# A change to a kernel

A Trainium2 kernel in raw Bass. Each change is traced through the code before it is run; then its result is given, and at the end why.

## The inputs

From the reference program:

~~~python
kernel_name = 'mk_seq_postln_d2_jaxref_r4_781a82'
~~~

The reference program's inputs, by name, type and shape:

~~~text
L0_attn_x: float32 [8, 512, 256]
L0_attn_in_proj_w: float32 [1024, 256]
L0_attn_conv_w: float32 [512, 1, 4]
L0_attn_conv_b: float32 [512]
L0_attn_x_proj_w: float32 [257, 512]
L0_attn_dt_proj_w: float32 [512, 1]
L0_attn_dt_proj_b: float32 [512]
L0_attn_A_log: float32 [1, 128]
L0_attn_norm_w: float32 [512]
L0_attn_out_proj_w: float32 [256, 512]
L0_ffn_w1_w: float32 [1024, 256]
L0_ffn_w1_s: float32 [1024]
L0_ffn_w2_w: float32 [1024, 256]
L0_ffn_w2_s: float32 [1024]
L0_ffn_h1_w: float32 [1024, 1024]
L0_ffn_h1_s: float32 [1024]
L0_ffn_h2_w: float32 [1024, 1024]
L0_ffn_h2_s: float32 [1024]
L0_ffn_w3_w: float32 [256, 1024]
L0_ffn_w3_s: float32 [256]
L1_attn_w_qkv: float32 [768, 256]
L1_attn_w_swiglu: float32 [512, 256]
L1_attn_w_out: float32 [256, 256]
L1_ffn_gate_w: float32 [256, 8]
L1_ffn_fc_w: float32 [8, 256, 1024]
L1_ffn_proj_w: float32 [8, 1024, 256]
~~~

## The kernel

This version passes the check below. Parts that the changes do not touch are left out, as marked.

~~~python
from contextlib import ExitStack
import concourse.bass as bass
from concourse import mybir
import numpy as np
F32 = mybir.dt.float32
BF16 = mybir.dt.bfloat16
U32 = mybir.dt.uint32
ALU = mybir.AluOpType
ACT = mybir.ActivationFunctionType
AX = mybir.AxisListType.X
P = 128
BATCH, SEQ, DIM = 8, 512, 256
INNER = 512
# ... lines 14 to 16 left out
EXPERTS = 8
TT = SEQ // P
# ... lines 19 to 23 left out
BLK = 32
# ... lines 25 to 30 left out
NORMS = 3
TILES = BATCH * TT
JOB = 256
# ... lines 34 to 39 stand in the diff
FIRST = 1
def hold(eng, passed):
    eng.sem_inc(passed, 1)
BY_DVE = (0, 1)
BY_PE = (2, 3)
def project_phase(nc, bank, d, used):
    with ExitStack() as ctx:
        def sb(name, shape, dt=F32):
            return ctx.enter_context(nc.sbuf_tensor(name, shape, dt))
# ... lines 49 to 52 left out
        def sem(name):
            counts.append(dma_sem(name))
            return counts[-1]
# ... lines 56 to 77 left out
        w_in = dma_sem("p_w_in")
        x_in = [dma_sem(f"p_x_in{q}") for q in range(2)]
# ... lines 80 to 110 left out
        def _(sp):
            for q in counts:
                sp.sem_inc(q, FIRST)
            for dst, src in ((wx, "wxT"), (cw, "conv_w"), (cb, "conv_b"), (ident, "ident"), (wbc, "wbcT"),
                             (dtw, "dt_w"), (dtb, "dt_b")):
                sp.dma_start(dst[:], d[src]).then_inc(wx_in if src == "wxT" else w_in, 16)
            def part_of(c, s):
                for key, cols in (("V_SEQ", slice(V_COL, B_COL)), ("B_SEQ", slice(B_COL, DT_COL)),
                                  ("DTD_SEQ", slice(DT_COL, CUT))):
                    sp.dma_start(d[key][c, s], part[:, s % 2, c, :, cols]).then_inc(part_out[s % 2], 16)
# ... lines 121 to 147 left out
        def _(pool):
            for s in range(BATCH):
                if s > 1:
                    pool.wait_ge(xi_ps, FIRST + (s - 1) * KI)
                pool.dma_start(xT[:, s % 2], d["xT"][s]).then_inc(x_in[s % 2], 16)
# ... lines 153 to 282 left out
        def _(dve):
# ... lines 284 to 329 left out
            def steps(s):
# ... lines 331 to 336 left out
                dve.scalar_tensor_tensor(out=val[:, s % 2, :, DT_COL:], in0=pre[:], scalar=0.0, in1=lnw[:],
                                         op0=ALU.max, op1=ALU.add).then_inc(val_ok, 1)
# ... lines 339 to 361 left out
LANES = 4
HALVES = BATCH // LANES
PAIR = 2
GROUPS = BATCH // PAIR
CHUNK = 64
CHUNKS = SEQ // CHUNK
HALF_STEPS = HALVES * CHUNK
SLOTS = GROUPS * CHUNK
STEPS = 4
ROW_BLOCKS = CHUNK // STEPS
YBLK = 16
RUNS = BATCH * (CHUNK + 1)
YBLKS = CHUNK // YBLK
DIAG = 8
RING = 4
BUFS = 2
# ... lines 378 to 408 left out
ORDER = sorted(USED_AT, key=lambda p: USED_AT[p])
# ... lines 410 to 418 left out
LATE = ("qk", "v", "swi", "wout")
# ... lines 420 to 423 left out
FULL = tuple(sorted(UNITS, key=lambda u: FIRST_USE[u]))
SHORT = tuple(n for n in FULL if n not in LATE)
TAIL = ("wz", "qk", "wo", "v", "w1a", "w2a", "w1b", "w2b", "swi", "wout", *(f"h1{j}" for j in range(KH)),
# ... lines 427 to 449 left out
QK_SQ_AT = {7: (0,), 8: (1,), 9: (2,), 10: (3,)}
QK_UNIT_AT = {12: ((0, 1), (1, 1)), 13: ((2, 1), (3, 1)), 14: ((0, 0), (1, 0)), 15: ((2, 0), (3, 0))}
NORM_0_AT = {17: (0,), 18: (1, 2, 3)}
NORM_2_AT = {106: (0,), 108: (1, 2, 3)}
LATER = 3
STORE_AT = (OUT_AT[1] + 16) // 2
DONE_AT = {u: USED_AT[p][1] // 2 for u, p in UNIT_OF.items()}
def share(slots, n, count):
    at, per = slots.index(n), count // len(slots)
    return range(at * per, (at + 1) * per)
def freed_by(product, i):
    if product == "swi":
        return ("sg_free", KD, i) if i < KD else ("hh_ok", KD, i - KD)
    return (*FREED_BY[product], i)
def place(m, name):
    if isinstance(m, int) and m == 0:
        at = SHORT.index(name)
        return at % WRING, at // WRING + 1
    if isinstance(m, int) and m == CHUNKS:
        at = LATE.index(name)
    elif isinstance(m, int) and m == CHUNKS - 1:
        at = TAIL.index(name)
    else:
        at = FULL.index(name)
    return at % WRING, len(SHORT) // WRING + (m - 1) * (len(FULL) // WRING) + at // WRING + 1
def stream_phase(nc, bank, d, used):
    with ExitStack() as ctx:
        def sb(name, shape, dt=F32):
            return ctx.enter_context(nc.sbuf_tensor(name, shape, dt))
        def sem(name):
            used.append(nc.alloc_semaphore(name))
            return used[-1]
# ... lines 482 to 521 left out
        tiles = (lambda a: a.rearrange("p (b g t) -> p b g t", b=TT, g=BATCH))
        tiles_by_batch = (lambda a: a.rearrange("p (b g t) -> p g b t", b=TT, g=BATCH))
        w_in = sem("s_w_in")
# ... lines 525 to 528 left out
        in_v = [[sem(f"s_in_v{r}{f}") for f in range(HALVES)] for r in range(BUFS)]
        in_b = [[sem(f"s_in_b{r}{f}") for f in range(HALVES)] for r in range(BUFS)]
# ... lines 531 to 535 left out
        pool_kept = sem("s_pool_kept")
        dve_kept = sem("s_dve_kept")
        h_ok = sem("s_h_ok")
# ... lines 539 to 545 stand in the diff
        k_in = sem("m_k_in")
        set_ok = sem("m_set_ok")
        const_ok = sem("m_const_ok")
# ... lines 549 to 551 left out
        DMA_SEMS = "xT_in x_in out_dma".split()
# ... lines 553 to 558 left out
        def S(name, m=""):
# ... lines 560 to 563 left out
        def _(sp):
            def row_block(j, buf, lanes):
                if 0 in lanes:
                    sp.wait_ge(x_ps, (j + 1) * (GROUPS * STEPS))
                    hold(sp, sp_passed)
                    sp.wait_ge(e_ps, (j + 1) * (HALVES * STEPS))
# ... lines 570 to 573 left out
                for s in lanes:
                    q, hf = 32 * (s % LANES), s // LANES
                    sp.dma_start(vrow[q:q + PAIRS, buf, hf], d["V_STEPS"][s, :, j].partition_broadcast(PARTS)).then_inc(in_v[buf][hf], 16)
                    sp.dma_start(brow[q:q + PAIRS, buf, hf], d["B_STEPS"][s, :, j].unsqueeze(1).broadcast_to([PARTS, PARTS, STEPS * STATE])).then_inc(in_b[buf][hf], 16)
            def dt_rows(k, slot):
                sp.wait_ge(pool_kept, 2 * k + 2)
                hold(sp, sp_passed)
                sp.dma_start(decay[:, slot].rearrange("p l d -> p (l d)"), d["DTP_HALF"][k].partition_broadcast(P)
                             ).then_inc(in_dt[slot], 16)
# ... lines 583 to 607 left out
            def weights(m, name, before):
# ... lines 609 to 611 left out
                slot, _ = place(m, name)
                src = d["w3s"][("w3a", "w3b").index(name)] if name in ("w3a", "w3b") else d["units"][UNITS.index(name)]
                sp.dma_start(w[:, slot], src).then_inc(in_w[slot], 16)
# ... lines 615 to 619 left out
            def chunk_x(m):
# ... lines 621 to 623 left out
                sp.dma_start(xa[:], d["x_chunk"][m]).then_inc(S("x_in"), 16)
# ... lines 625 to 645 left out
            def body(c, m, last):
                for k in range(HALF_STEPS):
                    if not (last and k + RING >= HALF_STEPS):
                        dt_rows(c * HALF_STEPS + k + RING, k % RING)
                    j, r = (k - 2) // (HALVES * STEPS) + 1, (k - 2) % (HALVES * STEPS)
                    if k >= 2 and r < 4 and not (last and j == ROW_BLOCKS):
# ... lines 652 to 660 stand in the diff
                        sp.wait_ge(w3_out, 32)
                        for i in range(WRING):
                            weights(0, SHORT[i], None)
# ... lines 664 to 672 left out
            sp.dma_start(unit[:], d["unit"]).then_inc(w_in, 16)
            sp.dma_start(a_log[:], d["A_log"]).then_inc(w_in, 16)
# ... lines 675 to 688 left out
            for c in range(2, CHUNKS - 1):
                body(c, c - 1, False)
            body(CHUNKS - 1, CHUNKS - 2, True)
            end = CHUNKS - 1
# ... lines 693 to 695 left out
                    store(end - 1)
                    stored(end - 1)
            for i in range(WRING):
# ... lines 699 to 705 stand in the diff
            pe.sem_inc(x_ps, X_CREDIT)
            pe.sem_inc(e_ps, E_CREDIT)
            pe.wait_ge(w_in, 32)
            def x_outer(c, n):
                t, g = n // GROUPS, n % GROUPS
                buf, hf, at = t // STEPS % BUFS, g // 2, t % STEPS
                if at == 0 and g % 2 == 0:
                    pe.wait_ge(in_v[buf][hf], (c * (ROW_BLOCKS // BUFS) + t // (STEPS * BUFS) + 1) * LANE_IN)
                    hold(pe, pe_passed)
                    pe.wait_ge(in_b[buf][hf], (c * (ROW_BLOCKS // BUFS) + t // (STEPS * BUFS) + 1) * LANE_IN)
# ... lines 716 to 723 left out
            def e_rows(c, k):
                t, hf = k // HALVES, k % HALVES
                buf = t // STEPS % BUFS
                if t % STEPS == 0 and hf == 0:
                    pe.wait_ge(in_e[buf], (c * (ROW_BLOCKS // BUFS) + t // (STEPS * BUFS) + 1) * HALVES * 16)
# ... lines 729 to 732 left out
            def contract(c, k):
# ... lines 734 to 738 left out
                at = t % YBLK
# ... lines 740 to 744 left out
            def loaded(m, name):
                slot, count = place(m, name)
                pe.wait_ge(in_w[slot], 16 * count)
            def bank_read(m, product, i, attn):
                at = ORDER.index((product, i)) - 1
                while not attn and ORDER[at][0] in OF_ATTENTION:
                    at -= 1
                before, j = ORDER[at]
# ... lines 753 to 757 left out
            def z(m, i, tail):
                if i == 0:
                    loaded(m, "wz")
                    pe.wait_ge(S("xT_in"), 16 * (m + 1))
                    if tail:
                        pe.wait_ge(h_ok, GROUPS + CHUNKS * SLOTS)
                        pe.wait_ge(S("x2_ok"), FIRST + m * 2)
                slot, _ = place(m, "wz")
# ... lines 766 to 776 left out
            def project(m, pair, i, tail):
# ... lines 778 to 780 left out
                slot, _ = place(m, "wo")
# ... lines 782 to 794 left out
            def gate(m, j, tail):
# ... lines 796 to 803 left out
                slot, _ = place(m, "w1a" if j < 4 else "w1b")
# ... lines 805 to 809 left out
            def up(m, j, tail):
                if j % 4 == 0:
                    loaded(m, "w2a" if j < 4 else "w2b")
                slot, _ = place(m, "w2a" if j < 4 else "w2b")
# ... lines 814 to 818 left out
            def hidden_1(m, j, ks, tail):
# ... lines 820 to 825 left out
                slot, _ = place(m, f"h1{j}")
# ... lines 827 to 831 left out
            def hidden_2(m, j, ks, tail):
# ... lines 833 to 838 left out
                slot, _ = place(m, f"h2{j}")
# ... lines 840 to 844 left out
            def mlp_out(m, pair, i, ks, tail):
# ... lines 846 to 850 left out
                for k in ks:
                    slot, _ = place(m, "w3a" if k < 4 else "w3b")
# ... lines 853 to 867 left out
            def q_and_k(m, i, tail):
# ... lines 869 to 873 left out
                slot, _ = place(m + 1, "qk")
# ... lines 875 to 892 left out
            def values(m, c, tail):
# ... lines 894 to 897 left out
                slot, _ = place(m + 1, "v")
# ... lines 899 to 903 left out
            def swiglu(m, i, tail):
# ... lines 905 to 911 left out
                slot, _ = place(m + 1, "swi")
# ... lines 913 to 918 left out
            def attended(m, pair, tail):
# ... lines 920 to 922 left out
                slot, _ = place(m + 1, "wout")
# ... lines 924 to 930 left out
            def mix(m, n, attn):
# ... lines 932 to 981 left out
                for pair in range(2):
                    if n == W3_AT[pair][0]:
                        bank_read(m, "w3", pair, attn)
                    if n in W3_AT[pair]:
                        at = W3_AT[pair].index(n)
# ... lines 987 to 1058 left out
        def _(act):
# ... lines 1060 to 1067 left out
            def diagonals(c, group):
                act.wait_ge(c_in, 16 * (c + 1))
                for hf in range(HALVES):
                    at = group % 2 * DIAG * (BLK + 1) + hf * YBLK
# ... lines 1072 to 1259 left out
            def body(c, m, last):
                attn = m is not None and not (isinstance(m, int) and m == 0)
                for k in range(HALF_STEPS):
# ... lines 1263 to 1271 left out
                    if k % (HALVES * DIAG) == 4:
                        group = k // (HALVES * DIAG) + 1
# ... lines 1274 to 1387 left out
        def _(dve):
# ... lines 1389 to 1407 left out
            def add(c, n):
# ... lines 1409 to 1436 left out
            def flat(t, pair):
# ... lines 1438 to 1611 left out
LEAD = 4
XS = 4
def expert_phase(nc, bank, d, out):
    with ExitStack() as ctx:
        def sb(name, shape, dt=F32):
            return ctx.enter_context(nc.sbuf_tensor(name, shape, dt))
# ... lines 1618 to 1624 stand in the diff
        fc = sb("e_fc", [P, 2, KD * HID])
        pj = sb("e_pj", [P, 2, KH * DIM])
        xs = sb("e_xs", [P, XS, JT, DIM])
        cT = sb("e_cT", [P, 2, KD, SEQ])
        hid = sb("e_hid", [P, 2, KH, JOB])
        made = sb("e_made", [P, 2, JT, DIM])
        top = sb("e_top", [P, 2, TILES, EXPERTS])
        ex = sb("e_ex", [P, TILES, EXPERTS])
        at = sb("e_at", [P, TILES, EXPERTS], U32)
        atf = sb("e_atf", [P, TILES, EXPERTS])
# ... lines 1635 to 1641 stand in the diff
        slotf = sb("e_slotf", [P, 2, TILES])
        slot = sb("e_slot", [P, 2, TILES], U32)
        whose = sb("e_whose", [P, JOBS])
        rows = sb("e_rows", [P, JOBS], U32)
        st = sb("e_st", [P, TILES, 6])
        mv = sb("e_mv", [P, TILES, 2])
        rstd = sb("e_rstd", [P, TILES])
        eps = sb("e_eps", [P, 1])
        w_in = sem("e_w_in")
# ... lines 1651 to 1659 stand in the diff
        xs_in = [sem(f"e_xs_in{k}") for k in range(XS)]
        fc_in = [sem(f"e_fc_in{k}") for k in range(2)]
        pj_in = [sem(f"e_pj_in{k}") for k in range(2)]
        T_ps, T_a, T_v = sem("e_T_ps"), sem("e_T_a"), sem("e_T_v")
        up_ps, up_ok, down_ps, made_ok = sem("e_up_ps"), sem("e_up_ok"), sem("e_down_ps"), sem("e_made_ok")
        made_out, made_free, sp_passed = sem("e_made_out"), sem("e_made_free"), sem("e_sp_passed")
        got_in = [sem(f"e_got_in{s}") for s in range(BATCH)]
        sum1, sum2, st_ok, mv_ok, ln_l, ln_ok, y_ok = (sem("e_" + n) for n in ("sum1", "sum2", "st_ok", "mv_ok", "ln_l",
                                                                              "ln_ok", "y_ok"))
        out_dma = sem("e_out_dma")
        NW = len(names)
        T0, D0 = 6, 4
# ... lines 1672 to 1686 stand in the diff
                sp.wait_ge(made_out, 16 * (j + 1))
# ... lines 1688 to 1697 stand in the diff
            for s in range(BATCH):
                sp.wait_ge(y_ok, (s + 1) * TT)
                sp.dma_start(out[s], got[:, 0, s * TT:(s + 1) * TT]).then_inc(out_dma, 16)
            sp.wait_ge(out_dma, 16 * BATCH)
        @block.gpsimd
        def _(pool):
            pool.memset(eps[:], LN_EPS).then_inc(eps_ok, 1)
            def fetch(j):
                if j >= 2:
                    pool.wait_ge(up_ps, LEAD + (j - 1) * (KH // 2))
                pool.indirect_dma_start(fc[:, j % 2], None, d["FC_ROWS"],
                                        bass.IndirectOffsetOnAxis(ap=rows[:, j:j + 1], axis=0)).then_inc(fc_in[j % 2], 16)
                if j >= 2:
# ... lines 1711 to 1728 stand in the diff
                    pool.indirect_dma_start(got[:, k, c], None, d["EXPERT_OUT"],
                                            bass.IndirectOffsetOnAxis(ap=slot[:, k, c:c + 1], axis=0)
                                            ).then_inc(got_in[c // TT], 16)
        @block.tensor
        def _(pe):
            for q in (T_ps, up_ps, down_ps):
                pe.sem_inc(q, LEAD)
            def product(dst, lhs, rhs, n):
                for k in range(n):
                    mm = pe.matmul(dst, lhs(k), rhs(k), start=(k == 0), stop=(k == n - 1))
                return mm
            def logits(s):
                pe.wait_ge(turn_a, s + 1)
                pe.wait_ge(turn_v, s + 1)
                for i in range(TT):
                    cols = slice((s * TT + i) * EXPERTS, (s * TT + i + 1) * EXPERTS)
# ... lines 1745 to 1752 stand in the diff
                    pe.wait_ge(turn_v, s - 1)
                for k in range(KD):
                    for i in range(TT):
# ... lines 1756 to 1771 stand in the diff
                    for i in range(JT):
                        mm = pe.transpose(bank[:, T0 + k, i * P:(i + 1) * P], xs[:, j % XS, i, k * P:(k + 1) * P],
                                          w["ident"][:])
                mm.then_inc(T_ps, 1)
            def up(j, r, n):
                pe.wait_ge(fc_in[r], 16 * (n + 1))
                pe.wait_ge(T_a, LEAD + j + 1)
                pe.wait_ge(T_v, LEAD + j + 1)
                for m in range(KH):
                    if m % 2 == 0:
                        pe.wait_ge(up_ok, LEAD + j * (KH // 2) + m // 2 + 1 - 4)
# ... lines 1783 to 1787 left out
            def down(j, r, n):
                pe.wait_ge(pj_in[r], 16 * (n + 1))
                pe.wait_ge(up_ok, LEAD + (j + 1) * (KH // 2))
                pe.wait_ge(made_ok, LEAD + j + 1 - 2)
                for i in range(JT):
                    mm = product(bank[:, D0 + r, i * DIM:(i + 1) * DIM],
                                 lambda k: hid[:, r, k, i * P:(i + 1) * P],
                                 lambda k: pj[:, r, k * DIM:(k + 1) * DIM], KH)
# ... lines 1796 to 1798 left out
            for j in range(1, RUN):
# ... lines 1800 to 1802 left out
            down(RUN - 1, (RUN - 1) % 2, (RUN - 1) // 2)
        @block.scalar
# ... lines 1805 to 1817 stand in the diff
                act.activation(cT[:, 0, 0, 0:JOB], bank[:, T0, 0:JOB], ACT.Copy).then_inc(T_a, 1)
            def gelu(j, r):
                act.wait_ge(down_ps, LEAD + j - 1)
                for m in range(KH // 2):
                    act.wait_ge(up_ps, LEAD + j * (KH // 2) + m + 1)
# ... lines 1823 to 1826 left out
            for j in range(1, RUN):
# ... lines 1828 to 1830 left out
            for s in range(BATCH):
                tiles = slice(s * TT, (s + 1) * TT)
                act.wait_ge(mv_ok, (s + 1) * TT)
                act.activation(rstd[:, tiles], mv[:, tiles, 1], ACT.Ln, bias=eps[:, 0:1]).then_inc(ln_l, 1)
                act.wait_ge(ln_l, s + 1)
                act.activation(rstd[:, tiles], rstd[:, tiles], ACT.Exp, scale=-0.5).then_inc(ln_ok, 1)
        @block.vector
# ... lines 1838 to 1886 stand in the diff
                                   ).then_inc(jobs_ok, 1)
            dve.wait_ge(jobs_ok, MOST + 1)
            dve.tensor_tensor(jobs[:, 2], jobs[:, 1], jobs[:, 0], ALU.subtract).then_inc(jobs_ok, 1)
            dve.tensor_scalar(whose[:], w["job"][:], jobs[:, 1, 0:1], None, ALU.is_ge).then_inc(whose_ok, 1)
            for e in range(1, EXPERTS):
                dve.wait_ge(whose_ok, e)
                dve.scalar_tensor_tensor(out=whose[:], in0=w["job"][:], scalar=jobs[:, 1, e:e + 1], in1=whose[:],
                                         op0=ALU.is_ge, op1=ALU.add).then_inc(whose_ok, 1)
            dve.wait_ge(whose_ok, EXPERTS)
# ... lines 1896 to 1914 stand in the diff
            dve.wait_ge(share_ok, 1)
            dve.reciprocal(share[:, 1], share[:, 0]).then_inc(share_ok, 1)
            dve.wait_ge(share_ok, 2)
            dve.tensor_tensor(share[:, 2], first, share[:, 1], ALU.mult).then_inc(share_ok, 1)
            dve.tensor_tensor(share[:, 3], second, share[:, 1], ALU.mult).then_inc(share_ok, 1)
            def turned(j):
                dve.wait_ge(T_ps, LEAD + j + 1)
                dve.tensor_copy(cT[:, 0, 1, 0:JOB], bank[:, T0 + 1, 0:JOB]).then_inc(T_v, 1)
            def result(j, r):
                dve.wait_ge(made_free, LEAD + j)
                dve.wait_ge(down_ps, LEAD + j + 1)
# ... lines 1926 to 1933 left out
            for s in range(BATCH):
                mine = range(s * TT, (s + 1) * TT)
                dve.wait_ge(got_in[s], 16 * 2 * TT)
                for c in mine:
                    dve.scalar_tensor_tensor(out=x[:, c], in0=got[:, 0, c], scalar=share[:, 2, c:c + 1],
                                             in1=x[:, c], op0=ALU.mult, op1=ALU.add).then_inc(sum1, 1)
                for c in mine:
                    dve.wait_ge(sum1, c + 1)
                    dve.scalar_tensor_tensor(out=x[:, c], in0=got[:, 1, c], scalar=share[:, 3, c:c + 1],
                                             in1=x[:, c], op0=ALU.mult, op1=ALU.add).then_inc(sum2, 1)
# ... lines 1944 to 1951 left out
                for c in mine:
                    dve.tensor_scalar(got[:, 0, c], x[:, c], mv[:, c, 0:1], rstd[:, c:c + 1],
                                      ALU.subtract, ALU.mult).then_inc(y_ok, 1)
def block_kernel(nc, d, out):
    with ExitStack() as ctx:
        bank = ctx.enter_context(nc.psum_tensor("bank", [P, 8, BANK], F32))
# ... lines 1958 to 1962 left out
        c_ = nc.dram_tensor("c_cols", (BATCH * STATE, SEQ), F32, kind="Internal").ap()
# ... lines 1964 to 1970 left out
        d["V_STEPS"] = v.rearrange("(c s n t) d -> s c n (t d)", c=PARTS, s=BATCH, t=STEPS)
        d["B_STEPS"] = b_.rearrange("(c s n t) d -> s c n (t d)", c=PARTS, s=BATCH, t=STEPS)
# ... lines 1973 to 1985 stand in the diff
        for phase in (project_phase, stream_phase):
            used = []
# ... lines 1988 to 1991 left out
def kernel(**inputs):
    import concourse.bacc as _bacc
    from concourse.bass_utils import run_bass_kernel_spmd as _run
    g = {k: np.asarray(v) for k, v in inputs.items()}
    def tall(a):
        return a.reshape(a.shape[0] // P, P, -1).transpose(1, 0, 2)
    def row(a):
        return np.broadcast_to(a.reshape(1, -1), (P, a.size))
# ... lines 2000 to 2002 left out
    w_in = g["L0_attn_in_proj_w"]
# ... lines 2004 to 2008 left out
    parts = {"wz": tall(w_in[INNER:].T), "qk": qkv[:, :, 0:2 * DIM], "v": qkv[:, :, 2 * DIM:],
# ... lines 2010 to 2019 left out
    arrays = {
# ... lines 2021 to 2023 left out
        "xT": x.transpose(0, 2, 1).reshape(BATCH, KD, P, SEQ).transpose(0, 2, 1, 3),
        "x_tiles": x.reshape(BATCH, TT, P, DIM).transpose(0, 2, 1, 3),
        "wxT": tall(w_in[:INNER].T), "wbcT": tall(xp.T),
        "conv_w": tall(g["L0_attn_conv_w"][:, 0]), "conv_b": col(g["L0_attn_conv_b"]),
        "dt_w": row(g["L0_attn_dt_proj_w"]), "dt_b": row(g["L0_attn_dt_proj_b"]),
        "A_log": g["L0_attn_A_log"].T, "norm_w": col(g["L0_attn_norm_w"]),
        "s1": col(g["L0_ffn_w1_s"]), "s2": col(g["L0_ffn_w2_s"]), "sh1": col(g["L0_ffn_h1_s"]),
        "sh2": col(g["L0_ffn_h2_s"]), "s3": row(g["L0_ffn_w3_s"]),
        "gate": tall(g["L1_ffn_gate_w"]),
        "fc": np.stack([tall(a) for a in g["L1_ffn_fc_w"]]), "pj": np.stack([tall(a) for a in g["L1_ffn_proj_w"]]),
# ... lines 2034 to 2040 stand in the diff
    nc = _bacc.Bacc("TRN2", target_bir_lowering=False, num_devices=1)
    d, feed = {}, {}
    for k, a in arrays.items():
        a = np.ascontiguousarray(a)
        feed[f"in_{k}"] = a
        d[k] = nc.dram_tensor(f"in_{k}", a.shape, mybir.dt.from_np(a.dtype), kind="ExternalInput").ap()
    out = nc.dram_tensor("out", (BATCH, P, TT, DIM), F32, kind="ExternalOutput").ap()
# ... lines 2048 to 2051 left out
~~~

## The check

Each version is built for the chip and then run in the instruction-level simulator with its race detector on. The run must end, and the outputs must be finite and agree with the reference within bounds. A version can fail by a data race, a semaphore race, a deadlock, NaN or inf, wrong values, a read of memory that it has not written, or a refusal by the build. The simulator fills memory that was never written with NaN and refuses most reads of bytes that still belong to an earlier tile.

## Change 1, to the kernel above

~~~diff
--- before.py
+++ after.py
@@ -34,6 +34,7 @@
 JT = JOB // P
 JOBS = 2 * BATCH * SEQ // JOB + EXPERTS
 MOST = BATCH * SEQ // JOB
+REGION = BATCH * SEQ
 RUN = JOBS - 1
 LN_EPS = 1e-5
 RMS_EPS = 1.1920929e-07
@@ -539,7 +540,6 @@
         diag_ok = sem("s_diag_ok")
         read_ok = sem("s_read_ok")
         y_cp = sem("s_y_cp")
-        filled = sem("s_filled")
         pe_passed = sem("s_pe_passed")
         sp_passed = sem("s_sp_passed")
         in_w = [sem(f"m_in_w{r}") for r in range(WRING)]
@@ -652,9 +652,6 @@
                         row_block(c * ROW_BLOCKS + j, j % BUFS, (2 * r, 2 * r + 1))
                     if k == 104 and not last:
                         c_cols(c + 1)
-                    if k % (HALVES * STEPS) == 0:
-                        sp.dma_start(d["SLOTS_FILL"][c * ROW_BLOCKS + k // (HALVES * STEPS)], d["x_rows"]
-                                     ).then_inc(filled, 16)
                     if m is None and k == 8:
                         fold_out()
                     if m is None and k == 24:
@@ -699,7 +696,6 @@
                 weights(CHUNKS, LATE[i], (end, TAIL[i - WRING]))
             store(end)
             stored(end)
-            sp.wait_ge(filled, 16 * ROW_BLOCKS * CHUNKS)
         @block.tensor
         def _(pe):
             pe.sem_inc(read_ok, READ_CREDIT)
@@ -1618,7 +1614,7 @@
         def sem(name):
             return ctx.enter_context(nc.semaphore(name))
         names = {"gate": [P, KD, EXPERTS], "ident": [P, P], "lane": [P, TILES * EXPERTS], "before": [P, P],
-                 "ones": [P, P], "fresh": [P, EXPERTS * TILES], "job": [P, JOBS], "pcol": [P, 1]}
+                 "ones": [P, P], "job": [P, JOBS], "pcol": [P, 1]}
         w = {k: sb("e_" + k, shape) for k, shape in names.items()}
         x = sb("e_x", [P, TILES, DIM])
         got = sb("e_got", [P, 2, TILES, DIM])
@@ -1635,7 +1631,18 @@
         pick = sb("e_pick", [P, 2, TILES, EXPERTS])
         both = sb("e_both", [P, TILES, EXPERTS])
         share = sb("e_share", [P, 4, TILES])
-        count = sb("e_count", [P, 3, EXPERTS, TILES])
+        cum = sb("e_cum", [P, TILES + 1, EXPERTS])
+        region = sb("e_region", [P, EXPERTS])
+        total = sb("e_total", [P, EXPERTS])
+        more = sb("e_more", [P, EXPERTS - 1])
+        moved = sb("e_moved", [P, EXPERTS])
+        slotd = sb("e_slotd", [P, 2, TILES])
+        slot_in = sb("e_slot_in", [P, 2, TILES], U32)
+        parts = sb("e_parts", [P, 2, EXPERTS - 1, JOBS])
+        of_job = sb("e_of_job", [P, 2, JOBS])
+        first_row = sb("e_first_row", [P, JOBS])
+        row_of = sb("e_row_of", [P, JT, JOBS])
+        source = sb("e_source", [P, JT, JOBS], U32)
         jobs = sb("e_jobs", [P, 3, EXPERTS])
         place = sb("e_place", [P, TILES, EXPERTS])
         placed = sb("e_placed", [P, 2, TILES, EXPERTS])
@@ -1651,9 +1658,12 @@
         x_in = [sem(f"e_x_in{s}") for s in range(BATCH)]
         turn_ps, turn_a, turn_v, lg_ps = sem("e_turn_ps"), sem("e_turn_a"), sem("e_turn_v"), sem("e_lg_ps")
         top_l, shifted, ex_ok, top_e, at_ok = (sem("e_" + n) for n in ("top_l", "shifted", "ex_ok", "top_e", "at_ok"))
-        atf_ok, pick_ok, both_ok, cnt_ps = (sem("e_" + n) for n in ("atf_ok", "pick_ok", "both_ok", "cnt_ps"))
-        cnt_ok, run_ok, jobs_ok, whose_ok, rows_ok = (sem("e_" + n) for n in ("cnt_ok", "run_ok", "jobs_ok",
-                                                                            "whose_ok", "rows_ok"))
+        atf_ok, pick_ok, both_ok, place_ps = (sem("e_" + n) for n in ("atf_ok", "pick_ok", "both_ok", "place_ps"))
+        cum_ok, total_ps, jobs_ok, whose_ok, rows_ok = (sem("e_" + n) for n in ("cum_ok", "total_ps", "jobs_ok",
+                                                                              "whose_ok", "rows_ok"))
+        region_ok, total_ok, in_ok, moved_ok = (sem("e_" + n) for n in ("region_ok", "total_ok", "in_ok", "moved_ok"))
+        parts_ok, of_job_ok, row_ok, source_ok = (sem("e_" + n) for n in ("parts_ok", "of_job_ok", "row_ok", "source_ok"))
+        headed = sem("e_headed")
         place_ok, placed_ok, slotf_ok, slot_ok, share_ok = (sem("e_" + n) for n in ("place_ok", "placed_ok", "slotf_ok",
                                                                                   "slot_ok", "share_ok"))
         scattered, all_out, eps_ok = sem("e_scattered"), sem("e_all_out"), sem("e_eps_ok")
@@ -1672,15 +1682,13 @@
         block = ctx.enter_context(nc.Block())
         @block.sync
         def _(sp):
+            sp.dma_start(d["REGION_HEADS"], d["x_rows"]).then_inc(headed, 16)
             for k in names:
                 sp.dma_start(w[k][:], d[k]).then_inc(w_in, 16)
             for s in range(BATCH):
                 sp.dma_start(x[:, s * TT:(s + 1) * TT], d["MIXED"][s]).then_inc(x_in[s], 16)
             sp.sem_inc(made_free, LEAD)
             sp.dma_start(made[:, 0, 0, 0:1], d["pcol"]).then_inc(made_out, 16)
-            sp.wait_ge(scattered, 16 * 2 * TILES)
-            for j in range(XS):
-                sp.dma_start(xs[:, j], d["SLOT_TILES"][j]).then_inc(xs_in[j], 16)
             def store(j, slot_):
                 sp.wait_ge(made_ok, LEAD + j + 1)
                 hold(sp, sp_passed)
@@ -1688,10 +1696,6 @@
                 sp.sem_inc(made_free, 1)
                 sp.dma_start(d["EXPERT_OUT_TILES"][j], made[:, slot_]).then_inc(made_out, 16)
             for j in range(RUN):
-                if j + XS < RUN:
-                    sp.wait_ge(T_ps, LEAD + j + 1)
-                    hold(sp, sp_passed)
-                    sp.dma_start(xs[:, j % XS], d["SLOT_TILES"][j + XS]).then_inc(xs_in[j % XS], 16)
                 store(j, j % 2)
             sp.wait_ge(made_out, 16 * (RUN + 1))
             sp.sem_inc(all_out, 1)
@@ -1711,18 +1715,33 @@
                     pool.wait_ge(down_ps, LEAD + j - 1)
                 pool.indirect_dma_start(pj[:, j % 2], None, d["PJ_ROWS"],
                                         bass.IndirectOffsetOnAxis(ap=rows[:, j:j + 1], axis=0)).then_inc(pj_in[j % 2], 16)
+            def tokens(j):
+                if j >= XS:
+                    pool.wait_ge(T_ps, LEAD + j - XS + 1)
+                for i in range(JT):
+                    pool.indirect_dma_start(xs[:, j % XS, i], None, d["SLOTS"],
+                                            bass.IndirectOffsetOnAxis(ap=source[:, i, j:j + 1], axis=0)
+                                            ).then_inc(xs_in[j % XS], 16)
+            pool.wait_ge(headed, 16)
+            for s in range(BATCH):
+                pool.wait_ge(x_in[s], 16)
+                pool.wait_ge(in_ok, s + 1)
+                for c in range(s * TT, (s + 1) * TT):
+                    for k in range(2):
+                        pool.indirect_dma_start(d["SLOTS"], bass.IndirectOffsetOnAxis(ap=slot_in[:, k, c:c + 1], axis=0),
+                                                x[:, c], None).then_inc(scattered, 16)
             pool.wait_ge(rows_ok, 1)
             for j in range(2):
                 fetch(j)
-            for s in range(BATCH):
-                pool.wait_ge(x_in[s], 16)
-            pool.wait_ge(slot_ok, 1)
-            for c in range(TILES):
-                for k in range(2):
-                    pool.indirect_dma_start(d["SLOTS"], bass.IndirectOffsetOnAxis(ap=slot[:, k, c:c + 1], axis=0),
-                                            x[:, c], None).then_inc(scattered, 16)
+            pool.wait_ge(source_ok, 1)
+            pool.wait_ge(scattered, 16 * 2 * TILES)
+            for j in range(XS):
+                tokens(j)
             for j in range(2, RUN):
                 fetch(j)
+                if j + 2 >= XS and j + 2 < RUN:
+                    tokens(j + 2)
+            pool.wait_ge(slot_ok, 1)
             pool.wait_ge(all_out, 1)
             for c in range(TILES):
                 for k in range(2):
@@ -1745,8 +1764,7 @@
                     mm = product(bank[:, 4, cols], lambda k: cT[:, s % 2, k, i * P:(i + 1) * P],
                                  lambda k: w["gate"][:, k], KD)
                 mm.then_inc(lg_ps, 1)
-            pe.wait_ge(w_in, 16 * NW)
-            for s in range(BATCH):
+            def turned_x(s):
                 pe.wait_ge(x_in[s], 16)
                 if s >= 2:
                     pe.wait_ge(turn_a, s - 1)
@@ -1756,16 +1774,29 @@
                         mm = pe.transpose(bank[:, s % 2 * KD + k, i * P:(i + 1) * P],
                                           x[:, s * TT + i, k * P:(k + 1) * P], w["ident"][:])
                 mm.then_inc(turn_ps, 1)
-                if s:
+            def ranks(s):
+                tiles = slice(s * TT, (s + 1) * TT)
+                cols = slice(s * TT * EXPERTS, (s + 1) * TT * EXPERTS)
+                pe.wait_ge(both_ok, s + 1)
+                pe.matmul(bank[:, 5, cols], w["before"][:], both[:, tiles].rearrange("p c e -> p (c e)"),
+                          start=True, stop=False)
+                pe.wait_ge(cum_ok, (s + 1) * TT)
+                pe.matmul(bank[:, 5, cols], w["ones"][:], cum[:, tiles].rearrange("p c e -> p (c e)"),
+                          start=False, stop=True).then_inc(place_ps, 1)
+            pe.wait_ge(w_in, 16 * NW)
+            for s in range(BATCH + 2):
+                if s < BATCH:
+                    turned_x(s)
+                if 1 <= s <= BATCH:
                     logits(s - 1)
-            logits(BATCH - 1)
-            pe.wait_ge(both_ok, 1)
-            flat = both[:].rearrange("p c e -> p (c e)")
-            pe.matmul(bank[:, 5, 0:TILES * EXPERTS], w["before"][:], flat, start=True, stop=True).then_inc(cnt_ps, 1)
-            pe.matmul(bank[:, 6, 0:TILES * EXPERTS], w["ones"][:], flat, start=True, stop=True).then_inc(cnt_ps, 1)
-            pe.wait_ge(place_ok, 2)
+                if s >= 2:
+                    ranks(s - 2)
+            pe.wait_ge(cum_ok, TILES + 1)
+            pe.matmul(bank[:, 6, 0:EXPERTS], w["ones"][:], cum[:, TILES], start=True, stop=True).then_inc(total_ps, 1)
+            pe.wait_ge(in_ok, BATCH)
+            pe.wait_ge(total_ok, 1)
             def turn(j):
-                pe.wait_ge(xs_in[j % XS], 16 * (j // XS + 1))
+                pe.wait_ge(xs_in[j % XS], 16 * JT * (j // XS + 1))
                 pe.wait_ge(T_a, LEAD + j)
                 pe.wait_ge(T_v, LEAD + j)
                 for k in range(KD):
@@ -1805,13 +1836,17 @@
         def _(act):
             for q in (T_a, up_ok):
                 act.sem_inc(q, LEAD)
+            def numerators(s):
+                act.wait_ge(shifted, s + 1)
+                act.activation(ex[:, s * TT:(s + 1) * TT], ex[:, s * TT:(s + 1) * TT], ACT.Exp).then_inc(ex_ok, 1)
             for s in range(BATCH):
                 act.wait_ge(turn_ps, s + 1)
                 if s >= 2:
                     act.wait_ge(lg_ps, s - 1)
                 act.activation(cT[:, s % 2, 0], bank[:, s % 2 * KD], ACT.Copy).then_inc(turn_a, 1)
-            act.wait_ge(shifted, 1)
-            act.activation(ex[:], ex[:], ACT.Exp).then_inc(ex_ok, 1)
+                if s:
+                    numerators(s - 1)
+            numerators(BATCH - 1)
             act.wait_ge(lg_ps, BATCH)
             def turned(j):
                 act.wait_ge(T_ps, LEAD + j + 1)
@@ -1838,49 +1873,72 @@
         def _(dve):
             for q in (T_v, made_ok):
                 dve.sem_inc(q, LEAD)
-            per_expert = [P, TILES, EXPERTS]
-            for s in range(BATCH):
+            of_group = [P, TT, EXPERTS]
+            logit = bank[:, 4, 0:TILES * EXPERTS].rearrange("p (c e) -> p c e", e=EXPERTS)
+            rank = bank[:, 5, 0:TILES * EXPERTS].rearrange("p (c e) -> p c e", e=EXPERTS)
+            def turned_x(s):
                 dve.wait_ge(turn_ps, s + 1)
                 if s >= 2:
                     dve.wait_ge(lg_ps, s - 1)
                 dve.tensor_copy(cT[:, s % 2, 1], bank[:, s % 2 * KD + 1]).then_inc(turn_v, 1)
-            dve.wait_ge(lg_ps, BATCH)
-            for c in range(TILES):
-                dve.max(top[:, 0, c], bank[:, 4, c * EXPERTS:(c + 1) * EXPERTS]).then_inc(top_l, 1)
-            logit = bank[:, 4, 0:TILES * EXPERTS].rearrange("p (c e) -> p c e", e=EXPERTS)
-            dve.wait_ge(top_l, TILES)
-            dve.tensor_tensor(ex[:], logit, top[:, 0, :, 0:1].broadcast_to(per_expert), ALU.subtract
-                              ).then_inc(shifted, 1)
-            dve.wait_ge(ex_ok, 1)
-            for c in range(TILES):
-                dve.max(top[:, 1, c], ex[:, c]).then_inc(top_e, 1)
-            for c in range(TILES):
-                dve.wait_ge(top_e, c + 1)
-                dve.max_index(at[:, c], top[:, 1, c], ex[:, c]).then_inc(at_ok, 1)
-            dve.wait_ge(at_ok, TILES)
-            dve.tensor_copy(atf[:], at[:]).then_inc(atf_ok, 1)
-            dve.wait_ge(atf_ok, 1)
+            def choose(s):
+                group, tiles = range(s * TT, (s + 1) * TT), slice(s * TT, (s + 1) * TT)
+                dve.wait_ge(lg_ps, s + 1)
+                for c in group:
+                    dve.max(top[:, 0, c], bank[:, 4, c * EXPERTS:(c + 1) * EXPERTS]).then_inc(top_l, 1)
+                dve.wait_ge(top_l, (s + 1) * TT)
+                dve.tensor_tensor(ex[:, tiles], logit[:, tiles], top[:, 0, tiles, 0:1].broadcast_to(of_group),
+                                  ALU.subtract).then_inc(shifted, 1)
+                dve.wait_ge(ex_ok, s + 1)
+                for c in group:
+                    dve.max(top[:, 1, c], ex[:, c]).then_inc(top_e, 1)
+                for c in group:
+                    dve.wait_ge(top_e, c + 1)
+                    dve.max_index(at[:, c], top[:, 1, c], ex[:, c]).then_inc(at_ok, 1)
+                dve.wait_ge(at_ok, (s + 1) * TT)
+                dve.tensor_copy(atf[:, tiles], at[:, tiles]).then_inc(atf_ok, 1)
+                dve.wait_ge(atf_ok, s + 1)
+                for k in range(2):
+                    dve.tensor_tensor(pick[:, k, tiles], lane[:, tiles], atf[:, tiles, k:k + 1].broadcast_to(of_group),
+                                      ALU.is_equal).then_inc(pick_ok, 1)
+                dve.wait_ge(pick_ok, 2 * (s + 1))
+                dve.tensor_tensor(both[:, tiles], pick[:, 0, tiles], pick[:, 1, tiles], ALU.add).then_inc(both_ok, 1)
+                dve.wait_ge(both_ok, s + 1)
+                for c in group:
+                    dve.wait_ge(cum_ok, c + 1)
+                    dve.tensor_tensor(cum[:, c + 1], cum[:, c], both[:, c], ALU.add).then_inc(cum_ok, 1)
+            def index(s):
+                tiles = slice(s * TT, (s + 1) * TT)
+                dve.wait_ge(place_ps, s + 1)
+                dve.tensor_tensor(place[:, tiles], rank[:, tiles], region[:].unsqueeze(1).broadcast_to(of_group),
+                                  ALU.add).then_inc(place_ok, 1)
+                dve.wait_ge(place_ok, s + 1)
+                for k in range(2):
+                    dve.tensor_tensor(placed[:, k, tiles], pick[:, k, tiles], place[:, tiles], ALU.mult
+                                      ).then_inc(placed_ok, 1)
+                dve.wait_ge(placed_ok, 2 * (s + 1))
+                dve.tensor_reduce(slotf[:, :, tiles], placed[:, :, tiles], AX, ALU.add).then_inc(slotf_ok, 1)
+                dve.wait_ge(slotf_ok, s + 1)
+                dve.tensor_copy(slot_in[:, :, tiles], slotf[:, :, tiles]).then_inc(in_ok, 1)
+            dve.memset(cum[:, 0], 0.0).then_inc(cum_ok, 1)
             dve.wait_ge(w_in, 16 * NW)
             lane = w["lane"][:].rearrange("p (c e) -> p c e", e=EXPERTS)
-            for k in range(2):
-                dve.tensor_tensor(pick[:, k], lane, atf[:, :, k:k + 1].broadcast_to(per_expert), ALU.is_equal
-                                  ).then_inc(pick_ok, 1)
-            dve.wait_ge(pick_ok, 2)
-            dve.tensor_tensor(both[:], pick[:, 0], pick[:, 1], ALU.add).then_inc(both_ok, 1)
-            dve.wait_ge(cnt_ps, 2)
-            tiles, running, earlier = count[:, 0], count[:, 1], count[:, 2]
-            dve.tensor_copy(tiles, bank[:, 6, 0:TILES * EXPERTS].rearrange("p (c e) -> p e c", e=EXPERTS)
-                            ).then_inc(cnt_ok, 1)
-            dve.wait_ge(cnt_ok, 1)
-            dve.tensor_tensor_scan(running.rearrange("p e c -> p (e c)"), w["fresh"][:],
-                                   tiles.rearrange("p e c -> p (e c)"), 0.0, ALU.mult, ALU.add).then_inc(run_ok, 1)
-            dve.wait_ge(run_ok, 1)
-            dve.tensor_tensor(earlier, running, tiles, ALU.subtract).then_inc(run_ok, 1)
-            total = running[:, :, TILES - 1]
-            dve.tensor_scalar(jobs[:, 0], total, 0.0, None, ALU.is_gt).then_inc(jobs_ok, 1)
+            dve.tensor_scalar(region[:], lane[:, 0], float(REGION), None, ALU.mult).then_inc(region_ok, 1)
+            dve.wait_ge(region_ok, 1)
+            for s in range(BATCH + 2):
+                if s < BATCH:
+                    turned_x(s)
+                if 1 <= s <= BATCH:
+                    choose(s - 1)
+                if s >= 2:
+                    index(s - 2)
+            dve.wait_ge(total_ps, 1)
+            dve.tensor_copy(total[:], bank[:, 6, 0:EXPERTS]).then_inc(total_ok, 1)
+            dve.wait_ge(total_ok, 1)
+            dve.tensor_scalar(jobs[:, 0], total[:], 0.0, None, ALU.is_gt).then_inc(jobs_ok, 1)
             for m in range(1, MOST):
                 dve.wait_ge(jobs_ok, m)
-                dve.scalar_tensor_tensor(out=jobs[:, 0], in0=total, scalar=float(m * JOB), in1=jobs[:, 0],
+                dve.scalar_tensor_tensor(out=jobs[:, 0], in0=total[:], scalar=float(m * JOB), in1=jobs[:, 0],
                                          op0=ALU.is_gt, op1=ALU.add).then_inc(jobs_ok, 1)
             dve.wait_ge(jobs_ok, MOST)
             dve.tensor_tensor_scan(jobs[:, 1], w["ones"][:, 0:EXPERTS], jobs[:, 0], 0.0, ALU.mult, ALU.add
@@ -1896,19 +1954,49 @@
             dve.tensor_scalar(whose[:], whose[:], float(EXPERTS - 1), float(P), ALU.min, ALU.mult).then_inc(whose_ok, 1)
             dve.wait_ge(whose_ok, EXPERTS + 1)
             dve.tensor_scalar(rows[:], whose[:], w["pcol"][:, 0:1], None, ALU.add).then_inc(rows_ok, 1)
+            dve.tensor_tensor(more[:], total[:, 1:], total[:, 0:EXPERTS - 1], ALU.subtract).then_inc(parts_ok, 1)
+            dve.wait_ge(parts_ok, 1)
+            for e in range(EXPERTS - 1):
+                dve.tensor_scalar(parts[:, 0, e], w["job"][:], jobs[:, 1, e:e + 1], jobs[:, 0, e:e + 1],
+                                  ALU.is_ge, ALU.mult).then_inc(parts_ok, 1)
+                dve.tensor_scalar(parts[:, 1, e], w["job"][:], jobs[:, 1, e:e + 1], more[:, e:e + 1],
+                                  ALU.is_ge, ALU.mult).then_inc(parts_ok, 1)
+            dve.wait_ge(parts_ok, 1 + 2 * (EXPERTS - 1))
+            for q in range(2):
+                dve.tensor_reduce(of_job[:, q], parts[:, q].rearrange("p e j -> p j e"), AX, ALU.add
+                                  ).then_inc(of_job_ok, 1)
+            dve.wait_ge(of_job_ok, 2)
+            dve.tensor_tensor(of_job[:, 0], w["job"][:], of_job[:, 0], ALU.subtract).then_inc(of_job_ok, 1)
+            dve.tensor_scalar(of_job[:, 1], of_job[:, 1], total[:, 0:1], -1.0, ALU.add, ALU.add).then_inc(of_job_ok, 1)
+            dve.wait_ge(of_job_ok, 4)
+            dve.tensor_scalar(of_job[:, 0], of_job[:, 0], float(JOB), w["pcol"][:, 0:1], ALU.mult, ALU.add
+                              ).then_inc(of_job_ok, 1)
+            dve.tensor_scalar(of_job[:, 1], of_job[:, 1], 0.0, None, ALU.max).then_inc(of_job_ok, 1)
+            dve.tensor_scalar(first_row[:], whose[:], float(REGION // P), None, ALU.mult).then_inc(of_job_ok, 1)
+            dve.wait_ge(of_job_ok, 7)
+            for i in range(JT):
+                dve.scalar_tensor_tensor(out=row_of[:, i], in0=of_job[:, 0], scalar=float(i * P), in1=of_job[:, 1],
+                                         op0=ALU.add, op1=ALU.min).then_inc(row_ok, 1)
+            for i in range(JT):
+                dve.wait_ge(row_ok, i + 1)
+                dve.tensor_tensor(row_of[:, i], row_of[:, i], first_row[:], ALU.add).then_inc(row_ok, 1)
+            dve.wait_ge(row_ok, 2 * JT)
+            dve.tensor_copy(source[:], row_of[:]).then_inc(source_ok, 1)
             dve.wait_ge(jobs_ok, MOST + 2)
-            dve.wait_ge(run_ok, 2)
-            dve.scalar_tensor_tensor(out=earlier, in0=jobs[:, 2].unsqueeze(2).broadcast_to([P, EXPERTS, TILES]),
-                                     scalar=float(JOB), in1=earlier, op0=ALU.mult, op1=ALU.add).then_inc(place_ok, 1)
-            dve.wait_ge(place_ok, 1)
-            dve.tensor_tensor(place[:], bank[:, 5, 0:TILES * EXPERTS].rearrange("p (c e) -> p c e", e=EXPERTS),
-                              earlier.rearrange("p e c -> p c e"), ALU.add).then_inc(place_ok, 1)
-            dve.wait_ge(place_ok, 2)
+            dve.scalar_tensor_tensor(out=moved[:], in0=jobs[:, 2], scalar=float(JOB), in1=region[:], op0=ALU.mult,
+                                     op1=ALU.subtract).then_inc(moved_ok, 1)
+            dve.wait_ge(moved_ok, 1)
+            dve.wait_ge(slotf_ok, BATCH)
             for k in range(2):
-                dve.tensor_tensor(placed[:, k], pick[:, k], place[:], ALU.mult).then_inc(placed_ok, 1)
-            dve.wait_ge(placed_ok, 2)
-            dve.tensor_reduce(slotf[:], placed[:], AX, ALU.add).then_inc(slotf_ok, 1)
-            dve.wait_ge(slotf_ok, 1)
+                dve.tensor_tensor(placed[:, k], pick[:, k],
+                                  moved[:].unsqueeze(1).broadcast_to([P, TILES, EXPERTS]), ALU.mult
+                                  ).then_inc(placed_ok, 1)
+            dve.wait_ge(placed_ok, 2 * (BATCH + 1))
+            dve.tensor_reduce(slotd[:], placed[:], AX, ALU.add).then_inc(slotf_ok, 1)
+            dve.wait_ge(slotf_ok, BATCH + 1)
+            dve.wait_ge(in_ok, BATCH)
+            dve.tensor_tensor(slotf[:], slotf[:], slotd[:], ALU.add).then_inc(slotf_ok, 1)
+            dve.wait_ge(slotf_ok, BATCH + 2)
             dve.tensor_copy(slot[:], slotf[:]).then_inc(slot_ok, 1)
             first, second = top[:, 1, :, 0], top[:, 1, :, 1]
             dve.tensor_tensor(share[:, 0], first, second, ALU.add).then_inc(share_ok, 1)
@@ -1973,13 +2061,12 @@
         d["DTD_STEPS"] = dtd.rearrange("(c n t h l) d -> h n c t (l d)", c=PARTS, t=STEPS, h=HALVES, l=LANES)
         d["DTP_HALF"] = dtp.rearrange("(k l) d -> k (l d)", l=LANES)
         mixed = nc.dram_tensor("mixed", (BATCH, P, TT, DIM), F32, kind="Internal").ap()
-        slots = nc.dram_tensor("slots", (JOBS * JOB, DIM), F32, kind="Internal").ap()
+        slots = nc.dram_tensor("slots", (EXPERTS * REGION, DIM), F32, kind="Internal").ap()
         outs = nc.dram_tensor("expert_out", (RUN * JOB, DIM), F32, kind="Internal").ap()
         d["MIXED"] = mixed
         d["SLOTS"], d["EXPERT_OUT"] = slots, outs
-        d["SLOTS_FILL"] = slots.rearrange("(n r) d -> n r d", n=CHUNKS * ROW_BLOCKS)
-        d["x_rows"] = d["x_tiles"].rearrange("s p i d -> (s p i) d")[0:JOBS * JOB // (CHUNKS * ROW_BLOCKS)]
-        d["SLOT_TILES"] = slots.rearrange("(j i p) d -> j p i d", i=JT, p=P)
+        d["REGION_HEADS"] = slots.rearrange("(e r) d -> e r d", e=EXPERTS)[:, 0]
+        d["x_rows"] = d["x_tiles"].rearrange("s p i d -> (s p i) d")[0:EXPERTS]
         d["EXPERT_OUT_TILES"] = outs.rearrange("(j i p) d -> j p i d", i=JT, p=P)
         d["FC_ROWS"] = d["fc"].rearrange("e p k h -> (e p) (k h)")
         d["PJ_ROWS"] = d["pj"].rearrange("e p k h -> (e p) (k h)")
@@ -2034,7 +2121,6 @@
         "ident": np.eye(P, dtype=np.float32),
         "lane": row(np.tile(np.arange(EXPERTS, dtype=np.float32), TILES)),
         "before": np.triu(np.ones((P, P), np.float32), 1), "ones": np.ones((P, P), np.float32),
-        "fresh": row(np.tile((np.arange(TILES) > 0).astype(np.float32), EXPERTS)),
         "job": row(np.arange(JOBS, dtype=np.float32)), "pcol": np.arange(P, dtype=np.float32).reshape(P, 1),
         "unit": np.ones((P, P), np.float32).astype(mybir.dt.np(BF16)),
     }
~~~

### Trace

1. Hunks.
- REGION = 4096.
- `filled`, the SLOTS_FILL DMAs and their final wait go.
- "fresh" leaves `names`; `count` gives way to cum, region, total, more, moved, slotd, slot_in, parts, of_job, first_row, row_of, source; new semaphores.
- SP: a REGION_HEADS DMA on `headed`; the xs loads and their `scattered` and `T_ps` waits go.
- Pool: scatter per batch by `slot_in`; tokens(j) gathers xs by `source`.
- PE: turned_x(s), logits(s-1), ranks(s-2) in one loop (banks 0-3, 4, 5); total in bank 6; turn waits 16*JT.
- ACT: Exp per batch.
- DVE: choose(s-1) reads bank 4, index(s-2) reads bank 5, then job indices.
- DRAM: slots becomes 32768 rows.

2. Constants. TT=4, TILES=32, JT=2, JOBS=40, RUN=39, MOST=16. KD=2 follows from DIM=256 and the k=0/1 split between ACT and DVE.

3. Program order.
PE: turned_x(0); turned_x(1), logits(0); turned_x(2), logits(1), ranks(0); turned_x(3), logits(2), ranks(1); and on to ranks(7).
DVE: turned_x(0); turned_x(1), choose(0); turned_x(2), choose(1), index(0); turned_x(3), choose(2), index(1).
ACT: copy(0); copy(1), num(0); copy(2), num(1).

4. Bank 4: can logits(1) write while choose(0) reads? choose(0) waits `lg_ps >= 1`, then runs `dve.max(top[:, 0, c], bank[:, 4, c*8:(c+1)*8])` and the subtract on `logit[:, tiles]`, columns 0..31. logits(1) writes columns 32..63 of bank 4, all 128 partitions, after `turn_a >= 2` and `turn_v >= 2`.
- turn_v reaches 2 at DVE turned_x(1), before choose(0). That gives no order.
- turn_a reaches 2 at ACT copy(1), before num(0). No order either.
- PE turned_x(2) precedes logits(1) and waits `turn_a >= 1`, `turn_v >= 1` and `x_in[2]`.
So after logits(0) PE runs 8 transposes and goes straight into logits(1), while DVE, released by the same `lg_ps` increment, runs four max, a wait and a subtract on bank 4. Nothing on PE waits on `top_l` or `shifted`. The two engines are unordered in bank 4.

5. Middle trip. logits(3) waits turn_v>=4, raised by DVE turned_x(3), which follows choose(1) and precedes choose(2). ranks(1), earlier on PE, waits both_ok>=2, also from choose(1). choose(2) reads columns 64..95 while logits(3) writes 96..127, unordered. Last pair: logits(7) waits turn_v>=8, raised before choose(6). The gap holds on every trip.

6. Do disjoint columns save it? The Trainium skill, PSUM — Partial Sum Buffer, states that two engines on one bank and 32-partition quadrant collide even at different addresses, with an error status and wrong reads, and that guards go by bank. The old code waited `dve.wait_ge(lg_ps, BATCH)` before its first bank 4 read; that line is removed. This is a bank conflict with no closing line.

7. Bank 5. index(0) waits place_ps>=1 and reads `rank[:, 0:4]`, columns 0..31. ranks(1) writes columns 32..63 after both_ok>=2 and cum_ok>=8, both raised in choose(1), which DVE runs directly before index(0). PE waits on `in_ok` only after the loop. PE needs turned_x(3) and logits(2) first, and logits(2) waits turn_v>=3, raised before choose(1). So ranks(1) is unordered against index(0): a second conflict, later than step 4.

8. Accumulation bits in bank 5. Each ranks opens with start=True and closes its group before the next opens. The next start clears bits, not data, so earlier columns stay readable. Closed.

9. cum counts. The memset gives cum_ok=1 and the add for tile c gives c+2 while writing cum[c+1]. ranks(s) reads cum[4s..4s+3]; cum[4s+3] comes from c=4s+2, at count 4s+4=(s+1)*TT, which matches. cum[32] comes from c=31 at 33=TILES+1, also matching. Each add waits `cum_ok >= c+1` for its input.

10. Deadlock? num(0) needs shifted>=1 from choose(0), which needs lg_ps>=1, which needs turn_a>=1 and turn_v>=1. choose(0) then needs ex_ok>=1 from num(0), after copy(1), needing turn_ps>=2, issued before logits(0). ranks(0) needs only choose(0). logits(2) needs copy(2), after num(0) and lg_ps>=1. ACT num(1) needs choose(1), after DVE turned_x(2), needing turn_ps>=3. At the end ranks(7) needs choose(7), at DVE trip 8. No cycle.

11. Bank 6. The total matmul follows cum_ok>=33; DVE copies after total_ps; turn(0) writes T0=6 after `total_ok >= 1`. Banks 4 and 5 are reused by down after `pe.wait_ge(in_ok, BATCH)`. Both guarded.

12. SLOTS written before read? rank lies below total[e], at most 4096, so slot_in = e*4096+rank is unique and in range. A gather row is min(local*256+p+128i, max(total[e]-1,0)) + e*4096, since first_row = (e*128)*32. of_job[1] telescopes to total[e]-1. A spare job clamps to expert 7's last row, or to row 0 of region 7 when it is empty, written by REGION_HEADS. `pool.wait_ge(headed, 16)` orders heads before scatters, and `scattered >= 1024` orders scatters before gathers. Every gathered row is written.

13. tokens schedule. tokens(0..3) first, then tokens(4..38) at j=2..36. tokens(4) waits T_ps>=5, turn(0) done with slot 0. turn(j) waits 32 per round, both DMAs. tokens(j+2) needs turn(j-2), and fetch(j) needs up and down of j-2; the PE job order is left out, so the interleaving is not traced further.

14. DVE tail counts: parts_ok 1+14=15; of_job_ok 2, 4, 7; row_ok 2 then 4; placed_ok 16+2=18; slotf_ok 8, 9, 10. The slotf rewrite waits in_ok>=8. slot = e*4096+rank+jobs2*256-e*4096, the old slot. `parts` reads jobs[:,1] and jobs[:,0], complete since MOST+1. Each DVE instruction has at most one PSUM input.

15. Space. Added bytes per partition: cum 1056, parts 2240, the rest about 1.8 KiB, against 3072 for count and 1024 for fresh removed. Growth is about 1 KiB. The semaphores grow by nine; the total cannot be formed from the printed lines.

16. Weighing. Counts, indices and written rows close, and no cycle appears. The missing order in bank 4, between logits(1) on PE and choose(0) on DVE, is structural on every schedule and comes first; bank 5 repeats it. The residual doubt is that the columns are disjoint, so a check by bytes alone would find nothing. The forecast is a PSUM bank conflict.

Verdict before the run: it fails with a data race (chance of passing: 14 in 100).

### Result

The version failed with a data race.

~~~text
PsumBankConflict: PSUM bank conflict (core 0): DVE READ(bank) and the earlier PE WRITE(bank) both use PSUM bank 4, partitions 0-31, and nothing orders them: the earlier instruction is PE instruction #12006 and engine DVE is only synchronized with PE instructions through #11992.
Prior Instruction I-57878 :  PE Matmult out=[dt.float32@bank_set+2096:[[4096, 128], [1, 8]]] in=[dt.float32@e_gate_set+8:[[16, 128], [1, 8]], dt.float32@e_cT_set+1792:[[2048, 128], [1, 128]]] start_tensor_calc=False stop_tensor_calc=True tile_size=(128, 128) tile_position=(0, 0) 
Current Instruction I-60461 : DVE Max wait:S[e_lg_ps]>=1 out=[dt.float32@e_top_set:[[512, 128], [1, 8]]] in=[dt.float32@bank_set+2048:[[4096, 128], [1, 8]]]  update:S[e_top_l]++1
~~~

## Trying a fix

Step 4 found this. Offset 2096 is bank 4, column 48: tile 6 in `logits(1)`; offset 2048 is tile 0 in `choose(0)`, behind `e_lg_ps` >= 1 only. PE must wait for `shifted`; step 7's twin in bank 5 needs `place_ok`.

~~~diff
--- before.py
+++ after.py
@@ -1758,4 +1758,6 @@
                 return mm
             def logits(s):
+                if s:
+                    pe.wait_ge(shifted, s)
                 pe.wait_ge(turn_a, s + 1)
                 pe.wait_ge(turn_v, s + 1)
@@ -1776,4 +1778,6 @@
                 mm.then_inc(turn_ps, 1)
             def ranks(s):
+                if s:
+                    pe.wait_ge(place_ok, s)
                 tiles = slice(s * TT, (s + 1) * TT)
                 cols = slice(s * TT * EXPERTS, (s + 1) * TT * EXPERTS)
~~~

`shifted` >= s follows the four max and the subtract of `choose(s-1)`; `place_ok` >= s follows the bank 5 read of `index(s-1)`. Both producers need only matmuls that PE issues earlier, so no cycle appears. The next increment of each count needs the matmuls behind the new wait, so the counts do not race. The remaining risk is a fault hidden so far in the Pool gathers, the scatter ordering or the job indices. Chance of passing: 77 in 100.

The patched version passed the check.

The run confirms that the two waits on PE let the build and the check pass; on a chip the patched version was not run. The patch cures the fault by ordering. It gives up the overlap of `logits(s)` with the bank 4 reads of `choose(s-1)`, and of `ranks(s)` with `index(s-1)`'s bank 5 read. No run tested the `place_ok` hunk alone. "need only matmuls" is false: later `choose` calls also follow ACT's `ex_ok`; the PE work behind that count is also issued before the new waits, so no cycle arises. "must" too: bank 7, idle until `turn(0)`, could take alternate logits.

## Why change 1 failed

The Trainium skill, PSUM — Partial Sum Buffer, gives the rule: two engines that access one bank and 32-partition quadrant at the same time collide even on disjoint columns, so such accesses must be ordered. The earlier kernel also kept all logits in one bank, protected by `dve.wait_ge(lg_ps, BATCH)` before the first read. A run on a chip can go wrong: by that page, accesses that overlap in time raise `PSUM_COLLISION` and the reader mostly gets wrong data.

The trace in hindsight. Steps 4 and 6 decided it. Step 15 is off in two small counts: the remaining tensors add 1756 bytes, about 1.7 KiB, and nine is the growth of the expert phase's semaphore declarations alone, eight over all declarations once `filled` is removed. The message settles step 16's doubt: the columns are disjoint and the check still objects, by bank and partitions 0-31. Step 2 inferred KD=2, whose definition is left out; the `e_cT` row of 2048 = 2·2·512 confirms it. Step 13 stopped at the left-out PE job order; the patched version ran to its end. Step 7's bank 5 conflict holds in the code, but the first run stopped before reporting it, and the patched version orders that pair. Step 12's claim that every gathered row is written agrees with the pass of the patched version, whose check refuses a read of unwritten memory.

To carry over. When a wait for all matmuls into a PSUM bank is replaced by a per-batch wait, check that the next batch's matmul goes to another bank or 32-partition quadrant, or is ordered after the read; disjoint columns of one bank and quadrant do not separate two engines.
